# A change to a kernel

A Trainium2 kernel in raw Bass. Each change is traced through the code before it is run; then its result is given, and at the end why.

## The inputs

The reference program's inputs, by name, type and shape:

~~~text
L0_attn_x: float32 [4, 512, 512]
L0_attn_Wq: float32 [512, 2048]
L0_attn_Wk: float32 [512, 2048]
L0_attn_Wv: float32 [512, 2048]
L0_attn_Wproj: float32 [2048, 512]
L0_attn_q_rms_w: float32 [128]
L0_attn_k_rms_w: float32 [128]
L0_attn_subln_w: float32 [128]
L0_ffn_w_router: float32 [512, 8]
L0_ffn_w_fc: float32 [8, 512, 512]
L0_ffn_w_proj: float32 [8, 512, 512]
~~~

## The kernel

This version passes the check below. Parts that the changes do not touch are left out, as marked.

~~~python
from contextlib import ExitStack
import numpy as np
import concourse.bass as bass
from concourse import mybir
dt = mybir.dt
F32, F32R = dt.float32, dt.float32r
ALU = mybir.AluOpType
ACT = mybir.ActivationFunctionType
AX = mybir.AxisListType
P = 128
B, T, C = 4, 512, 512
H, D = 16, 128
EPS = 1e-5
NT = B * T // P
TB = T // P
CT = C // P
HG = 4
NHG = H // HG
GW = HG * D
MASKED = 1e30
E = 8
F = 512
FT = F // P
SLOT_TILES = 2 * NT + E - 1
REGION_TILES = NT + 1
SPARE_TILE = E * REGION_TILES
WB = 24
RAW = 8
W_ROUNDS = NHG * CT
def proj_block(s):
    return (s % 3) * CT + s // 3 if s < 3 * CT else s
def expert_block(e):
    return (CT + FT) * ((e + 2) % 3)
def one(ap):
# ... lines 35 to 41 stand in the diff
    with ctx:
        def sb(name, shape, dtype=F32):
            return ctx.enter_context(nc.sbuf_tensor(name, shape, dtype))
        dist = sb("dist", [P, T])
        slopes = sb("slopes", [P, H])
        qkw = sb("qkw", [P, 2])
        q_scale = sb("q_scale", [P, 1])
        half = sb("half", [P, HG])
        eps = sb("eps", [P, HG])
        x_raw = sb("x_raw", [P, 2, CT * P])
        x_hi = sb("x_hi", [P, 2, CT * P], F32R)
        x_lo = sb("x_lo", [P, 2, CT * P], F32R)
        kt_hi = sb("kt_hi", [P, 2, HG, T], F32R)
        kt_lo = sb("kt_lo", [P, 2, HG, T], F32R)
        vs = sb("vs", [P, 2, TB, GW])
        qt_hi = sb("qt_hi", [P, HG, P], F32R)
        qt_lo = sb("qt_lo", [P, HG, P], F32R)
        ksq = sb("ksq", [P, GW])
        qsq = sb("qsq", [P, GW])
# ... lines 61 to 67 stand in the diff
        prob_t = sb("prob_t", [P, T])
        small = sb("small", [P, 64])
        k_ms, q_ms, y_ms = small[:, 0:4], small[:, 4:8], small[:, 8:12]
        k_me, q_me, y_me = small[:, 12:16], small[:, 16:20], small[:, 20:24]
        k_r, q_r, y_r = small[:, 24:28], small[:, 28:32], small[:, 32:36]
        least = small[:, 36:40]
        row_sum = small[:, 40:48]
        sum_eps = small[:, 48:56]
        def ps(name):
            return ctx.enter_context(nc.psum_tensor(name, [P, GW], F32))
        k_ps, q_ps, v_ps = ps("k_ps"), ps("q_ps"), ps("v_ps")
        kt_ps, qt_ps = ps("kt_ps"), ps("qt_ps")
        score_ps, prob_ps, y_ps = ps("score_ps"), ps("prob_ps"), ps("y_ps")
        const_loaded = sem("const_loaded")
        x_loaded = [sem("x_loaded0"), sem("x_loaded1")]
        w_loaded, w_first = sem("w_loaded"), [sem(f"w_first{m}") for m in range(3)]
        w_rounded, w_ready = sem("w_rounded"), sem("w_ready")
        x_rounded, x_ready = sem("x_rounded"), sem("x_ready")
        k_projected, q_projected, v_projected = sem("k_projected"), sem("q_projected"), sem("v_projected")
        k_squared, q_squared, y_squared = sem("k_squared"), sem("q_squared"), sem("y_squared")
        k_summed, q_summed, y_summed = sem("k_summed"), sem("q_summed"), sem("y_summed")
        k_biased, q_biased, y_biased = sem("k_biased"), sem("q_biased"), sem("y_biased")
        k_rstd, q_rstd, y_rstd = sem("k_rstd"), sem("q_rstd"), sem("y_rstd")
# ... lines 91 to 97 left out
        y_stored = [sem("y_stored0"), sem("y_stored1")]
        set_up, scale_set, biases_set = sem("set_up"), sem("scale_set"), sem("biases_set")
        block = ctx.enter_context(nc.Block())
        its = NHG * B
# ... lines 102 to 107 left out
        last_it = its - 1
        @block.sync
        def _(sp):
            for b in range(2):
                sp.nop(nofuse=True).then_inc(y_stored[b], 16)
            first = w_all[0:CT, :, :].rearrange("c p (m j) -> m p c j", m=3)
            for m, at in FIRST[0:2]:
                sp.dma_start(w_raw[:, at:at + CT, :], first[m]).then_inc(w_first[m], 16)
                if m == 1:
                    sp.dma_start(x_raw[:, 0, :], x_t[0]).then_inc(x_loaded[0], 16)
            sp.dma_start(ident[:, :], ident_d).then_inc(const_loaded, 16)
            sp.dma_start(qkw[:, :], qk_w).then_inc(const_loaded, 16)
            sp.dma_start(dist[:, :], dist_d).then_inc(const_loaded, 16)
            sp.dma_start(slopes[:, :], slopes_d).then_inc(const_loaded, 16)
            sp.dma_start(x_raw[:, 1, :], x_t[1]).then_inc(x_loaded[1], 16)
            sp.dma_start(subln[:, :], subln_d).then_inc(y_first, 16)
            sp.wait_ge(w_ready, CT)
            sp.dma_start(w_raw[:, 0:CT, :], first[2]).then_inc(w_first[2], 16)
            for n in (2, 3):
                sp.wait_ge(x_ready, n - 1)
                sp.dma_start(x_raw[:, n % 2, :], x_t[n]).then_inc(x_loaded[n % 2], 16)
            def body(it, last):
                sp.wait_ge(w_ready, it * 3 + 3 * (CT - 1) + 1)
                sp.dma_start(w_raw[:, bass.ds(raw_block(it, 0), 3), :].rearrange("p m j -> p (m j)"),
                             rows_of(w_all[bass.ds(it + CT, 1), :, :])).then_inc(w_loaded, 16)
                for i in range(TB):
                    if last and i == 1:
                        sp.wait_ge(w_ready, last_it * 3 + 3 * CT)
                        sp.wait_ge(y_stored[1], 16 * (((NHG - 1) * NT + 1) // 2 + 2))
                        sp.dma_start(w_raw[:, CT:2 * CT, :], y_of_tile[0]).then_inc(y_first, 16)
                    if not last:
                        sp.wait_ge(x_ready, it * TB + i + 3)
                        sp.dma_start(x_raw[:, i % 2, :], rows_of(x_t[bass.ds((it * TB + i + 4) % NT, 1), :, :]))\
                            .then_inc(x_loaded[i % 2], 16)
                    sp.wait_ge(y_normed, it * TB + i + 1)
                    sp.dma_start(rows_of(y_scratch[bass.ds(it * TB + i, 1), :, :]),
                                 yn[:, i % 2, :]).then_inc(y_stored[i % 2], 16)
            with sp.Fori(0, last_it) as it:
                body(it, False)
# ... lines 147 to 154 stand in the diff
                act.wait_ge(projected, count)
                nc.scalar.activation(out[:, :], src[:, :], ACT.Square, scale=float(D) ** -0.5).then_inc(done, 1)
            def round_x(parity, loaded):
                act.wait_ge(x_loaded[parity], loaded)
                nc.scalar.activation(x_hi[:, parity, :], x_raw[:, parity, :], ACT.Copy).then_inc(x_rounded, 1)
            def round_k(parity, i, count):
                act.wait_ge(k_turned, count)
                nc.scalar.activation(
                    kt_hi[:, bass.ds(parity, 1), :, i * P:(i + 1) * P].rearrange("p a h t -> p (a h) t"),
                    kt_ps[:, :].rearrange("p (h t) -> p h t", h=HG), ACT.Copy).then_inc(k_rounded, 1)
            def round_q(count):
                act.wait_ge(q_turned, count)
                nc.scalar.activation(qt_hi[:, :, :], qt_ps[:, :].rearrange("p (h t) -> p h t", h=HG),
                                     ACT.Copy, scale=q_scale[:, 0:1]).then_inc(q_rounded, 1)
            def keep_v(parity, i, count):
                act.wait_ge(v_projected, count)
                nc.scalar.activation(one(vs[:, bass.ds(parity, 1), i, :]), v_ps[:, :], ACT.Copy)\
                    .then_inc(v_ready, 1)
            for m, at in FIRST:
                act.wait_ge(w_first[m], 16)
                if m == 1:
                    round_x(0, 16)
                for c in range(CT):
                    if m == 2:
                        act.wait_ge(w_ready, 2 * CT)
                    nc.scalar.activation(w_hi[:, w_block(0, m, c), :], w_raw[:, at + c, :], ACT.Copy)\
# ... lines 181 to 191 left out
            def body(it, last):
                for i in range(TB):
                    n = it * TB + i
                    width = P * (i + 1)
                    nxt, nxt_i = (it % 2, i + 1) if i < TB - 1 else ((it + 1) % 2, 0)
                    ahead = not (last and i == TB - 1)
                    def softmax(h):
                        act.wait_ge(logits_ready, n * HG + h + 1)
                        nc.scalar.activation(prob[:, 0:width], logit[:, 0:width], ACT.Exp, scale=-1.0,
                                             bias=least[:, h:h + 1],
                                             accum_out=row_sum[:, (i % 2) * HG + h:(i % 2) * HG + h + 1])\
                            .then_inc(probs_ready, 1)
                    def keep_prob_t(h):
                        act.wait_ge(probs_turned, n * HG + h + 1)
# ... lines 206 to 217 left out
                    if i < 3:
                        act.wait_ge(w_loaded, it * 16 + 16)
                        nc.scalar.activation(
                            one(w_hi[:, bass.ds(w_block((it // CT + 1) % 2, i, it % CT), 1), :]),
                            one(w_raw[:, bass.ds(raw_block(it, i), 1), :]), ACT.Copy).then_inc(w_rounded, 1)
# ... lines 223 to 232 left out
                    half_ = slice((i % 2) * HG, (i % 2 + 1) * HG)
                    act.wait_ge(probs_ready, n * HG + HG)
# ... lines 235 to 240 left out
        def _(pool):
# ... lines 242 to 246 left out
            def rstd_y(parity, count):
                rstd(y_ms, y_me, y_r, y_summed, y_biased, y_rstd, count, sum_eps[:, parity * HG:(parity + 1) * HG])
# ... lines 249 to 251 left out
            def body(it, last):
                for i in range(TB):
                    rstd_y((i + 1) % 2, it * TB + i + 1)
                    if not (last and i == TB - 1):
                        rstd_kq(it * TB + i + 2)
# ... lines 257 to 261 left out
            rstd_y(1, its * TB + 1)
        @block.vector
        def _(dve):
            def heads(ap):
                return ap.rearrange("p (h d) -> p h d", h=HG)
# ... lines 267 to 269 left out
            def normalise(out, src, r, ready, count, done):
                dve.wait_ge(ready, count)
                nc.vector.tensor_tensor(heads(out), heads(src[:, :]),
                                        r.unsqueeze(2).to_broadcast([P, HG, D]), ALU.mult).then_inc(done, 1)
# ... lines 274 to 282 left out
            def split_k(parity, i, count):
# ... lines 284 to 286 left out
                nc.vector.tensor_tensor(lo, kt_ps[:, :].rearrange("p (h t) -> p h t", h=HG), hi, ALU.subtract)\
# ... lines 288 to 292 left out
            for s, (m, at) in enumerate(FIRST):
                if m == 1:
                    split_x(0, 1)
                for c in range(CT):
                    dve.wait_ge(w_rounded, s * CT + c + 1)
                    blk = w_block(0, m, c)
                    nc.vector.tensor_tensor(w_lo[:, blk, :], w_raw[:, at + c, :], w_hi[:, blk, :],
                                            ALU.subtract).then_inc(w_ready, 1)
            dve.wait_ge(const_loaded, 64)
# ... lines 302 to 313 left out
            def set_biases(hg):
                for h in range(HG):
                    nc.vector.tensor_scalar(bias[:, h, :], dist[:, :], slopes[:, bass.ds(hg * HG + h, 1)], None,
                                            ALU.mult).then_inc(biases_set, 1)
                dve.wait_ge(biases_set, hg * HG + HG)
                dve.nop(nofuse=True)
            def body(hg, b, last):
                it = hg * B + b
                for i in range(TB):
                    n = it * TB + i
                    width = P * (i + 1)
                    nxt, nxt_i = (it % 2, i + 1) if i < TB - 1 else ((it + 1) % 2, 0)
                    ahead = not (last and i == TB - 1)
                    def logits(h):
                        dve.wait_ge(scored, n * HG + h + 1)
# ... lines 329 to 335 left out
                    dve.wait_ge(y_stored[i % 2], it * 32 + 16 * (i // 2 + 1))
                    normalise(yn[:, i % 2, :], y_ps, y_r, y_rstd, n + 1, y_normed)
# ... lines 338 to 353 left out
                    if i < 3:
                        dve.wait_ge(w_rounded, it * 3 + 3 * CT + i + 1)
                        blk = w_block((hg + 1) % 2, i, b)
                        nc.vector.tensor_tensor(
                            one(w_lo[:, bass.ds(blk, 1), :]), one(w_raw[:, bass.ds(raw_block(it, i), 1), :]),
                            one(w_hi[:, bass.ds(blk, 1), :]), ALU.subtract).then_inc(w_ready, 1)
            with dve.Fori(0, NHG - 1) as hg:
# ... lines 361 to 363 left out
            set_biases(NHG - 1)
            with dve.Fori(0, B - 1) as b:
                body(NHG - 1, b, False)
            body(NHG - 1, B - 1, True)
            row_means(ysq, y_ms, y_squared, its * TB + 1, y_summed)
            dve.wait_ge(y_stored[0], 16 * (its * TB // 2 + 1))
            normalise(yn[:, 0, :], y_ps, y_r, y_rstd, its * TB + 1, y_normed)
        @block.tensor
        def _(pe):
            def project(out, m, x_buf, parity, first=0, last=3 * CT):
                for s in range(first, last):
                    c, part = divmod(s, 3)
                    xs = (x_hi, x_hi, x_lo)[part][:, x_buf, c * P:(c + 1) * P]
                    ws = one((w_hi, w_lo, w_hi)[part][:, bass.ds(w_block(parity, m, c), 1), :])
                    mm = nc.tensor.matmul(out[:, :], xs, ws, start=(s == 0), stop=(s == 3 * CT - 1))
                return mm
            def turn(out, src, done):
                for h in range(HG):
                    mm = nc.tensor.transpose(out[:, h * P:(h + 1) * P], src[:, h * D:(h + 1) * D], ident[:, :])
# ... lines 383 to 385 left out
            for s, ((m, _at), out, done) in enumerate(zip(FIRST, (k_ps, q_ps, v_ps),
# ... lines 387 to 391 left out
            pe.wait_ge(const_loaded, 64)
# ... lines 393 to 396 left out
            def body(it, last):
                for i in range(TB):
                    n = it * TB + i
                    now = it % 2
                    xb = (i + 1) % 2
                    wp = (it // B) % 2 if i < TB - 1 else ((it + 1) // B) % 2
                    width = P * (i + 1)
                    ahead = not (last and i == TB - 1)
                    def score(h):
                        for part in range(3):
                            qs = (qt_hi, qt_hi, qt_lo)[part][:, h, :]
                            ks = (kt_hi, kt_lo, kt_hi)[part]
                            keys = ks[:, bass.ds(now, 1), h, 0:width]
                            keys = keys.to_broadcast([P, 2, P]) if i == 0 else one(keys)
                            mm = nc.tensor.matmul(score_ps[:, 0:max(width, 2 * P)], qs, keys,
                                                  start=(part == 0), stop=(part == 2))
                        mm.then_inc(scored, 1)
                    def turn_probs(h):
                        pe.wait_ge(probs_ready, n * HG + h + 1)
                        for j in range(i + 1):
                            mm = nc.tensor.transpose(prob_ps[:, j * P:(j + 1) * P], prob[:, j * P:(j + 1) * P],
                                                     ident[:, :])
                        mm.then_inc(probs_turned, 1)
                    def attend(h):
                        pe.wait_ge(prob_t_ready, n * HG + h + 1)
# ... lines 422 to 430 left out
                    if ahead:
                        pe.wait_ge(x_ready, n + 2)
                        if i == TB - 1:
# ... lines 434 to 438 left out
                        project(q_ps, 0, xb, wp).then_inc(q_projected, 1)
                    pe.wait_ge(v_ready, n + 1)
                    pe.wait_ge(y_normed, n + 1)
                    attend(0)
                    turn_probs(1)
                    score(2)
                    if ahead:
                        pe.wait_ge(k_normed, n + 2)
                        turn(kt_ps, kn, k_turned)
                        project(v_ps, 2, xb, wp, 0, 4)
                    attend(1)
                    turn_probs(2)
                    score(3)
                    if ahead:
                        project(v_ps, 2, xb, wp, 4, 8)
                        pe.wait_ge(q_normed, n + 2)
                        turn(qt_ps, qn, q_turned)
                    attend(2)
                    turn_probs(3)
                    if ahead:
                        project(v_ps, 2, xb, wp, 8, 12).then_inc(v_projected, 1)
                    attend(3).then_inc(y_done, 1)
# ... lines 461 to 466 stand in the diff
    with engine.Fori(1, NT // 2 - 1) as half:
        for b in range(2):
            step(half * 2 + b, b, half)
    for s in (NT - 2, NT - 1):
# ... lines 471 to 477 stand in the diff
    ctx = ExitStack()
    with ctx:
        def sb(name, shape, dtype=F32):
            return ctx.enter_context(nc.sbuf_tensor(name, shape, dtype))
        w_r = sb("w_r", [P, CT, E])
        before = sb("before", [P, P])
        experts = sb("experts", [P, E])
        run = sb("run", [P, E])
        y_raw = sb("y_raw", [P, 2, NHG, GW])
        yt_hi = sb("yt_hi", [P, NHG, GW], F32R)
        yt_lo = sb("yt_lo", [P, NHG, GW], F32R)
        x_nat = sb("x_nat", [P, 2, C])
        res = sb("res", [P, C])
        stats = sb("stats", [P, 6])
        mean_var = sb("mean_var", [P, 2])
        var_eps = sb("var_eps", [P, 1])
        rstd = sb("rstd", [P, 1])
        half = sb("half2", [P, 1])
        eps = sb("eps2", [P, 1])
        x1_t = sb("x1_t", [P, C])
        ones = sb("ones", [P, P])
        floors = sb("floors", [P, E * NT])
        tiles = sb("tiles", [P, SLOT_TILES * E])
# ... lines 501 to 510 left out
        choice = sb("choice", [P, 2])
        taken = sb("taken", [P, 2, E])
        both = sb("both", [P, E])
        next_slot = sb("next_slot", [P, E])
        pick = sb("pick", [P, 2, E])
        slot_f = sb("slot_f", [P, 2])
        def ps(name):
            return ctx.enter_context(nc.psum_tensor(name, [P, C], F32))
        turn_ps = [ps(f"turn_ps{g}") for g in range(NHG)]
        out_ps = [ps("out_ps0"), ps("out_ps1")]
        x1_ps, router_ps = ps("x1_ps"), ps("router_ps")
        rank_ps, total_ps = router_ps[:, E:2 * E], router_ps[:, 2 * E:3 * E]
        const_loaded, table_step = sem("p_const_loaded"), sem("table_step")
        wp_loaded, wp_rounded, wp_ready = sem("wp_loaded"), sem("wp_rounded"), sem("wp_ready")
        y_loaded = [sem("y_loaded0"), sem("y_loaded1")]
        x_loaded = [sem("xn_loaded0"), sem("xn_loaded1")]
        set_up = sem("p_set_up")
        y_turned, yt_rounded, yt_ready = sem("y_turned"), sem("yt_rounded"), sem("yt_ready")
        projected, summed, stats_done = sem("projected"), sem("res_summed"), sem("stats_done")
        var_ready, var_biased, rstd_ready = sem("var_ready"), sem("var_biased"), sem("rstd_ready")
        x1_ready, x1_turned, x1_t_ready = sem("x1_ready"), sem("x1_turned"), sem("x1_t_ready")
        x1_kept = sem("x1_kept")
        routed, logits_kept, best_found = sem("routed"), sem("logits_kept"), sem("best_found")
        best_placed, chosen, taken_set = sem("best_placed"), sem("chosen"), sem("taken_set")
        both_ready, ranked, run_ready = sem("both_ready"), sem("ranked"), sem("run_ready")
        next_ready, picked, slot_summed = sem("next_ready"), sem("picked"), sem("slot_summed")
        slots_ready, we_loaded = sem("slots_ready"), sem("we0_loaded")
        block = ctx.enter_context(nc.Block())
        y_tiles = y_scratch[1:1 + NHG * NT, :, :].rearrange("(g t) p c -> t p g c", g=NHG)
        x_tiles = x_d.rearrange("(t p) c -> t p c", p=P)
        LAST = NHG - 1
        def tile_of(tiles, t):
            return tiles[t] if isinstance(t, int) else rows_of(tiles[bass.ds(t, 1), :, :])
        @block.sync
        def _(sp):
            def load_y(t, b):
                src = y_tiles[t] if isinstance(t, int) else \
                    y_tiles[bass.ds(t, 1), :, :, :].rearrange("o p g c -> (o p) g c")
                sp.dma_start(y_raw[:, b, :, :], src).then_inc(y_loaded[b], 16)
            def load_x(t, b):
                sp.dma_start(x_nat[:, b, :], tile_of(x_tiles, t)).then_inc(x_loaded[b], 16)
            sp.dma_start(w_raw[:, 0:CT, :], w_last).then_inc(wp_loaded, 16)
            load_y(1, 1)
# ... lines 554 to 562 stand in the diff
                    sp.nop(nofuse=True)
                    load_x(s + 1, 1 - b)
            token_steps(sp, step)
            sp.wait_ge(ends_known, 1)
            pad(sp, 0)
        @block.scalar
        def _(act):
            def round_y(g, count):
                act.wait_ge(y_turned, count)
                nc.scalar.activation(yt_hi[:, g, :], turn_ps[g][:, :], ACT.Copy, scale=subln[:, 0:1])\
                    .then_inc(yt_rounded, 1)
            def keep_x1(t, b):
                act.wait_ge(x1_turned, t + 1)
# ... lines 576 to 584 stand in the diff
            act.wait_ge(wp_loaded, 16)
            for h in range(HG):
                nc.scalar.activation(w_hi[:, proj_block(LAST * HG + h), :], w_raw[:, h, :], ACT.Copy)\
                    .then_inc(wp_rounded, 1)
            def step(s, b, h):
                for g in range(NHG):
                    if not (isinstance(s, int) and s == NT - 1):
                        round_y(g, s * NHG + NHG + g + 1)
                    if g == 1 and not before_step(s, 1):
                        keep_x1(s - 1, 1 - b)
            token_steps(act, step)
# ... lines 596 to 617 stand in the diff
                pool.wait_ge(var_biased, t + 1)
                nc.gpsimd.tensor_tensor(rstd[:, :], var_eps[:, :], half[:, :], ALU.pow).then_inc(rstd_ready, 1)
            def dispatch(t, b):
                pool.wait_ge(slots_ready, t + 1)
                pool.nop(nofuse=True)
                for j in range(2):
                    pool.indirect_dma_start(slots_x, bass.IndirectOffsetOnAxis(ap=slot_now[:, b, j:j + 1], axis=0),
                                            x1_now[:, b, :], None).then_inc(dispatched[b], 16)
# ... lines 626 to 631 stand in the diff
            token_steps(pool, step)
            inverse_std(NT - 1)
            dispatch(NT - 2, 0)
            dispatch(NT - 1, 1)
        @block.vector
        def _(dve):
            def split_y(g, count):
                dve.wait_ge(yt_rounded, count)
                nc.vector.scalar_tensor_tensor(yt_lo[:, g, :], turn_ps[g][:, :], subln[:, 0:1],
                                               yt_hi[:, g, :], ALU.mult, ALU.subtract).then_inc(yt_ready, 1)
            def add_residual(t, b, loaded):
                dve.wait_ge(projected, t + 1)
                dve.wait_ge(x_loaded[b], loaded)
                nc.vector.tensor_tensor(res[:, :], out_ps[b][:, :], x_nat[:, b, :], ALU.add).then_inc(summed, 1)
                dve.wait_ge(summed, t + 1)
                nc.vector.bn_stats(stats[:, :], res[:, :]).then_inc(stats_done, 1)
                dve.wait_ge(stats_done, t + 1)
                dve.nop(nofuse=True)
# ... lines 650 to 655 stand in the diff
                nc.vector.tensor_scalar(x1_now[:, b, :], res[:, :], mean_var[:, 0:1], rstd[:, 0:1],
                                        ALU.subtract, ALU.mult).then_inc(x1_ready, 1)
            def choose(t):
                dve.wait_ge(routed, t + 1)
                nc.vector.tensor_copy(logits[:, :], router_ps[:, 0:E]).then_inc(logits_kept, 1)
                dve.wait_ge(logits_kept, t + 1)
                dve.nop(nofuse=True)
                nc.vector.max(best[:, :], logits[:, :]).then_inc(best_found, 1)
                dve.wait_ge(best_found, t + 1)
                dve.nop(nofuse=True)
                nc.vector.max_index(best_at[:, :], best[:, :], logits[:, :]).then_inc(best_placed, 1)
                out = gap[:, t:t + 1] if isinstance(t, int) else gap[:, bass.ds(t, 1)]
                nc.vector.tensor_tensor(out, best[:, 1:2], best[:, 0:1], ALU.subtract)
                dve.wait_ge(best_placed, t + 1)
                nc.vector.tensor_copy(choice[:, :], best_at[:, 0:2]).then_inc(chosen, 1)
                dve.wait_ge(chosen, t + 1)
                nc.vector.tensor_tensor(taken[:, :, :], experts[:, :].unsqueeze(1).to_broadcast([P, 2, E]),
                                        choice[:, :].unsqueeze(2).to_broadcast([P, 2, E]), ALU.is_equal)\
                    .then_inc(taken_set, 1)
                dve.wait_ge(taken_set, t + 1)
                nc.vector.tensor_tensor(both[:, :], taken[:, 0, :], taken[:, 1, :], ALU.add).then_inc(both_ready, 1)
            def place(t, b):
                dve.wait_ge(ranked, t + 1)
                dve.wait_ge(run_ready, t + 1)
                nc.vector.tensor_tensor(next_slot[:, :], rank_ps, run[:, :], ALU.add).then_inc(next_ready, 1)
                nc.vector.tensor_tensor(run[:, :], total_ps, run[:, :], ALU.add).then_inc(run_ready, 1)
# ... lines 682 to 688 left out
                nc.vector.tensor_copy(slot_now[:, b, :], slot_f[:, :]).then_inc(slots_ready, 1)
                out = slot[:, t, :] if isinstance(t, int) else one(slot[:, bass.ds(t, 1), :])
                nc.vector.tensor_copy(out, slot_f[:, :])
            def slot_tables():
# ... lines 693 to 698 left out
                nc.vector.tensor_copy(run_i[:, :], run[:, :]).then_inc(ends_known, 1)
                then(nc.vector.tensor_tensor(over[:, :, :], run[:, :].unsqueeze(2).to_broadcast([P, E, NT]),
                                             floors[:, :].rearrange("p (e t) -> p e t", e=E), ALU.is_gt))
# ... lines 702 to 704 left out
                tile_numbers = tiles[:, :].rearrange("p (k e) -> p k e", e=E)
# ... lines 706 to 717 left out
                nc.vector.tensor_copy(bases[:, :], floors[:, :].rearrange("p (e t) -> p e t", e=E)[:, :, 0])
# ... lines 719 to 722 left out
            dve.wait_ge(y_first, 32)
            for g in range(NHG):
                split_y(g, g + 1)
            for h in range(HG):
                dve.wait_ge(wp_rounded, h + 1)
                blk = proj_block(LAST * HG + h)
                nc.vector.tensor_tensor(w_lo[:, blk, :], w_raw[:, h, :], w_hi[:, blk, :],
                                        ALU.subtract).then_inc(wp_ready, 1)
            dve.wait_ge(const_loaded, 96)
            dve.nop(nofuse=True).then_inc(run_ready, 1)
            def step(s, b, h):
                turning = not (isinstance(s, int) and s == NT - 1)
# ... lines 735 to 738 left out
                if turning:
                    split_y(0, s * NHG + NHG + 1)
                if not before_step(s, 1):
                    layernorm(s - 1, 1 - b, None if before_step(s, 3) else 32 * h - 32 + 32 * b)
                if turning:
                    split_y(1, s * NHG + NHG + 2)
                    split_y(2, s * NHG + NHG + 3)
                if not before_step(s, 1):
                    choose(s - 1)
                if turning:
                    split_y(3, s * NHG + NHG + 4)
# ... lines 750 to 757 left out
        def _(pe):
            def turn_y(src, g):
                for h in range(HG):
                    mm = nc.tensor.transpose(turn_ps[g][:, h * P:(h + 1) * P],
                                             src[:, h * P:(h + 1) * P], ident[:, :])
                mm.then_inc(y_turned, 1)
            def project(b, g):
                for h in range(HG):
                    for part in range(3):
                        ys = (yt_hi, yt_hi, yt_lo)[part][:, g, h * P:(h + 1) * P]
                        ws = (w_hi, w_lo, w_hi)[part][:, proj_block(g * HG + h), :]
                        mm = nc.tensor.matmul(out_ps[b][:, :], ys, ws, start=(g == h == part == 0),
                                              stop=(g == NHG - 1 and h == HG - 1 and part == 2))
                return mm
            def turn_x1(t, b):
                pe.wait_ge(x1_ready, t + 1)
                for c in range(CT):
                    mm = nc.tensor.transpose(x1_ps[:, c * P:(c + 1) * P], x1_now[:, b, c * P:(c + 1) * P], ident[:, :])
                mm.then_inc(x1_turned, 1)
            def route(t):
                pe.wait_ge(x1_t_ready, t + 1)
                for c in range(CT):
                    mm = nc.tensor.matmul(router_ps[:, 0:E], x1_t[:, c * P:(c + 1) * P], w_r[:, c, :],
                                          start=(c == 0), stop=(c == CT - 1))
                mm.then_inc(routed, 1)
            def rank(t):
                pe.wait_ge(both_ready, t + 1)
                nc.tensor.matmul(rank_ps, before[:, :], both[:, :], start=True, stop=True)
                nc.tensor.matmul(total_ps, ones[:, :], both[:, :], start=True, stop=True).then_inc(ranked, 1)
            pe.wait_ge(y_first, 32)
            for g in range(NHG):
                turn_y(w_raw[:, CT + g, :], g)
            def step(s, b, h):
                for g in range(NHG):
                    pe.wait_ge(yt_ready, s * NHG + g + 1)
                    if before_step(s, 1) and g == LAST:
                        pe.wait_ge(wp_ready, HG)
                    mm = project(b, g)
                    if g == NHG - 1:
                        mm.then_inc(projected, 1)
                    if not (isinstance(s, int) and s == NT - 1):
# ... lines 799 to 801 left out
                    if not before_step(s, 1):
                        if g == 1:
                            turn_x1(s - 1, 1 - b)
                        if g == 2:
                            if before_step(s, 2):
                                pe.wait_ge(const_loaded, 96)
# ... lines 808 to 815 left out
def expert_phase(nc, sem, w_experts, slots_x, slots_y, out_d, tables, shared):
    ident, w_raw, w_hi, w_lo, x1, x1_now, gap, slot, slot_now, we_split, dispatched = shared
    run_i, end_i, n_tiles, bases, owner, from_tile, zeros, ends_known, tables_known, pad = tables
    ctx = ExitStack()
    with ctx:
        def sb(name, shape, dtype=F32):
            return ctx.enter_context(nc.sbuf_tensor(name, shape, dtype))
# ... lines 823 to 828 left out
        xs = sb("xs", [P, 2, C])
        xt_hi = sb("xt_hi", [P, 2, C], F32R)
        xt_lo = sb("xt_lo", [P, 2, C], F32R)
# ... lines 832 to 835 left out
        yo = sb("yo", [P, 2, C])
        GB = RAW // 2
        acc = sb("acc", [P, C])
        res = sb("res3", [P, 2, C])
# ... lines 840 to 845 left out
        fin = sb("fin", [P, 2, C])
        def ps(name):
            return ctx.enter_context(nc.psum_tensor(name, [P, C], F32))
# ... lines 849 to 853 left out
        we_loaded = sem("we_loaded")
# ... lines 855 to 870 left out
        def slot_steps(engine, slot_step):
            with engine.Fori(0, LOOPED) as pair:
# ... lines 873 to 876 left out
        def more(k, ahead):
            return (k if isinstance(k, int) else 2 * LOOPED - 1) + ahead < SLOT_TILES
        @block.sync
        def _(sp):
            for b in range(2):
                sp.nop(nofuse=True).then_inc(yo_stored[b], 16)
            def load(k, b):
                at = sp.value_load(from_tile[0:1, k:k + 1] if isinstance(k, int) else from_tile[0:1, bass.ds(k, 1)],
# ... lines 885 to 900 left out
            def slot_step(k, b, h):
# ... lines 902 to 909 left out
                out = y_slots[k] if isinstance(k, int) else rows_of(y_slots[bass.ds(k, 1), :, :])
# ... lines 911 to 920 left out
        def _(pool):
            def load_and_split(e, end):
                blk = expert_block(e)
                src = w_experts[e] if isinstance(e, int) else rows_of(w_experts[bass.ds(e, 1), :, :])
                if end is not None:
                    pool.dma_start(w_raw[:, :, :].rearrange("p s f -> p (s f)"), src).then_inc(we_loaded, 16)
                    pool.wait_ge(down_done, end)
                    pool.nop(nofuse=True)
                hi = w_hi[:, blk:blk + WT, :] if isinstance(e, int) else w_hi[:, bass.ds(blk, WT), :]
                pool.dma_start(hi.rearrange("p s f -> p (s f)"), src).then_inc(we_loaded, 16)
                if end is None:
                    pool.dma_start(w_raw[:, :, :].rearrange("p s f -> p (s f)"), src).then_inc(we_loaded, 16)
                pool.wait_ge(we_loaded, 32 * e)
                for s in range(WT):
                    hi, lo = (w[:, blk + s, :] if isinstance(e, int) else one(w[:, bass.ds(blk + s, 1), :])
                              for w in (w_hi, w_lo))
                    nc.gpsimd.tensor_tensor(lo, w_raw[:, s, :], hi, ALU.subtract).then_inc(we_split, 1)
# ... lines 938 to 947 left out
            def gather(t):
                if t >= GB:
                    pool.wait_ge(summed, t - GB + 1)
                for j in range(2):
                    pool.indirect_dma_start(w_raw[:, t % GB * 2 + j, :], None, slots_y,
# ... lines 953 to 993 left out
        def _(dve):
# ... lines 995 to 1042 left out
            for t in range(NT):
                b = t % 2
                dve.wait_ge(gathered[t % GB], 32 * (t // GB + 1))
                nc.vector.scalar_tensor_tensor(acc[:, :], w_raw[:, t % GB * 2, :], gate[:, 0, t:t + 1],
                                               x1[:, t, :], ALU.mult, ALU.add).then_inc(acc_done, 1)
                dve.wait_ge(acc_done, t + 1)
                nc.vector.scalar_tensor_tensor(res[:, b, :], w_raw[:, t % GB * 2 + 1, :], gate[:, 1, t:t + 1],
# ... lines 1050 to 1058 left out
        def _(pe):
            def turn_x(b, loaded):
                pe.wait_ge(xs_loaded[b], loaded)
                for c in range(CT):
                    mm = nc.tensor.transpose(xt_ps[b][:, c * P:(c + 1) * P], xs[:, b, c * P:(c + 1) * P], ident[:, :])
                mm.then_inc(xs_turned, 1)
            def times(out, b, hi, lo, first_block):
                for c in range(CT):
                    for part in range(3):
                        a = (hi, hi, lo)[part][:, b, c * P:(c + 1) * P]
                        w = one((w_hi, w_lo, w_hi)[part][:, bass.ds(first_block + c, 1), :])
                        mm = nc.tensor.matmul(out[:, :], a, w, start=(c == part == 0), stop=(c == CT - 1 and part == 2))
                return mm
            def load_owner(k):
                at = owner[0:1, k:k + 1] if isinstance(k, int) else owner[0:1, bass.ds(k, 1)]
                return pe.value_load(at, min_val=0, max_val=E - 1)
            def up(b, e, count):
                pe.wait_ge(xt_ready, count)
                pe.wait_ge(we_split, WT * e + WT)
                times(h_ps[b], b, xt_hi, xt_lo, expert_block(e)).then_inc(up_done, 1)
# ... lines 1079 to 1082 left out
            def slot_step(k, b, h):
                pe.wait_ge(hid_ready, k + 2)
                for c in range(FT):
                    mm = nc.tensor.transpose(ht_ps[b][:, c * P:(c + 1) * P], hid[:, b, c * P:(c + 1) * P], ident[:, :])
                mm.then_inc(hid_turned, 1)
                if more(k, 1):
                    up(1 - b, load_owner(k + 1), k + 2)
                if more(k, 2):
                    turn_x(b, h * 16 + 32)
                e = load_owner(k)
                pe.wait_ge(ht_ready, k + 1)
                times(ye_ps[b], b, ht_hi, ht_lo, expert_block(e) + CT).then_inc(down_done, 1)
            slot_steps(pe, slot_step)
def build(nc, a, out_d):
    y_scratch = nc.dram_tensor("y_scratch", [NHG * NT + 1, P, GW], F32).ap()
    slots_x = nc.dram_tensor("slots_x", [(SPARE_TILE + 1) * P, C], F32).ap()
    slots_y = nc.dram_tensor("slots_y", [SLOT_TILES * P, C], F32).ap()
    ctx = ExitStack()
    with ctx:
        def sem(name):
            return ctx.enter_context(nc.semaphore(name))
        def sb(name, shape, dtype=F32):
            return ctx.enter_context(nc.sbuf_tensor(name, shape, dtype))
        w_raw = sb("w_raw", [P, RAW, GW])
        w_hi = sb("w_hi", [P, WB, GW], F32R)
# ... lines 1108 to 1116 stand in the diff
        def pad(engine, e):
            if e == E:
                at = SPARE_TILE * P
                rows = slots_x[at:at + P, :]
            else:
                at = engine.value_load(run_i[0:1, e:e + 1], min_val=0, max_val=(SPARE_TILE - 1) * P)
                rows = slots_x[bass.ds(at, P), :]
            engine.dma_start(rows, zeros[:, :]).then_inc(padded[e > 0], 16)
        pad.done = padded
        tables = (run_i,
                  sb("end_i", [P, E], dt.int32),
                  sb("n_tiles", [P, E]),
                  sb("bases", [P, E]),
                  sb("owner", [P, SLOT_TILES], dt.int32),
# ... lines 1131 to 1142 stand in the diff
def layout(inputs):
    x = np.ascontiguousarray(inputs["L0_attn_x"]).reshape(B * T, C)
    row, col = np.arange(P)[:, None], np.arange(T)[None, :]
    dist = (T - P + row - col).astype(np.float32)
    dist[dist < 0] = MASKED
    slopes = np.array([2.0 ** (-(i + 1) / 2) for i in range(H)], np.float32)
    def rows(v):
        return np.ascontiguousarray(np.broadcast_to(np.asarray(v, np.float32).reshape(1, -1), (P, np.size(v))))
    qkv = np.stack([np.asarray(inputs["L0_attn_W" + m]).reshape(CT, P, NHG, GW) for m in "qkv"])
    proj = np.asarray(inputs["L0_attn_Wproj"]).reshape(NHG * HG, P, C)
    w_all = np.concatenate([qkv.transpose(3, 1, 2, 0, 4).reshape(W_ROUNDS, P, 3 * GW),
                            proj[:3 * CT].reshape(CT, 3, P, C).transpose(0, 2, 1, 3).reshape(CT, P, 3 * C)])
    experts = np.concatenate([np.asarray(inputs["L0_ffn_w_fc"]).reshape(E, CT, P, F),
                              np.asarray(inputs["L0_ffn_w_proj"]).reshape(E, FT, P, C)], axis=1)
    bases = np.arange(E) * REGION_TILES * P
    floors = bases[:, None] + np.concatenate([[-1], P * np.arange(1, NT)])[None, :]
    return {
        "x_t": np.ascontiguousarray(x.reshape(NT, P, CT, P).transpose(0, 3, 2, 1)).reshape(NT, P, CT * P),
        "x": x,
        "w_all": np.ascontiguousarray(w_all),
        "w_last": np.ascontiguousarray(proj[3 * CT:].transpose(1, 0, 2)),
        "w_experts": np.ascontiguousarray(experts.transpose(0, 2, 1, 3)).reshape(E, P, (CT + FT) * F),
        "qk_w": np.ascontiguousarray(np.stack([inputs["L0_attn_q_rms_w"], inputs["L0_attn_k_rms_w"]], axis=1)),
        "subln_w": np.ascontiguousarray(inputs["L0_attn_subln_w"]).reshape(D, 1),
        "w_router": np.ascontiguousarray(inputs["L0_ffn_w_router"]),
        "ident": np.eye(P, dtype=np.float32), "dist": dist, "slopes": rows(slopes),
        "before": np.triu(np.ones((P, P), np.float32), 1),
        "experts": rows(np.arange(E)), "bases": rows(bases), "floors": rows(floors),
        "tiles": rows(np.repeat(np.arange(SLOT_TILES), E)),
    }
def kernel(**inputs):
# ... lines 1174 to 1178 left out
    out_d = nc.dram_tensor("out", [B * T, C], F32, kind="ExternalOutput").ap()
    build(nc, aps, out_d)
    result = run_bass_kernel_spmd(nc, [{f"in_{n}": v for n, v in arrays.items()}], core_ids=[0])
    return result.results[0]["out"].reshape(B, T, C)
~~~

## The check

Each version is built for the chip and then run in the instruction-level simulator with its race detector on. The run must end, and the outputs must be finite and agree with the reference within bounds. A version can fail by a data race, a semaphore race, a deadlock, NaN or inf, wrong values, a read of memory that it has not written, or a refusal by the build. The simulator fills memory that was never written with NaN and refuses most reads of bytes that still belong to an earlier tile.

## Change 1, to the kernel above

~~~diff
--- before.py
+++ after.py
@@ -35,7 +35,7 @@
     return ap.rearrange("p o c -> p (o c)")
 def rows_of(ap):
     return ap.rearrange("o p c -> (o p) c")
-def attention_phase(nc, sem, x_t, w_all, qk_w, consts, y_scratch, ident, w_raw, w_hi, w_lo, y_first, subln_d, subln):
+def attention_phase(nc, sem, x_t, w_all, qk_w, consts, y_scratch, ident, w_raw, w_hi, w_lo, y_first, subln_d, subln, yn):
     ident_d, dist_d, slopes_d = consts
     y_of_tile = y_scratch[1:1 + NHG * NT, :, :].rearrange("(g t) p c -> t p g c", g=NHG)
     ctx = ExitStack()
@@ -61,7 +61,6 @@
         ysq = sb("ysq", [P, GW])
         kn = sb("kn", [P, GW])
         qn = sb("qn", [P, GW])
-        yn = sb("yn", [P, 2, GW])
         bias = sb("bias", [P, HG, T])
         logit = sb("logit", [P, T])
         prob = sb("prob", [P, T])
@@ -147,8 +146,6 @@
             body(last_it, True)
             sp.wait_ge(y_normed, its * TB + 1)
             sp.dma_start(y_scratch[its * TB, :, :], yn[:, 0, :]).then_inc(y_stored[0], 16)
-            sp.wait_ge(y_stored[0], 16 * (its * TB // 2 + 2))
-            sp.wait_ge(y_stored[1], 16 * (its * TB // 2 + 1))
         @block.scalar
         def _(act):
             def square(out, src, projected, count, done):
@@ -461,6 +458,10 @@
             with pe.Fori(0, last_it) as it:
                 body(it, False)
             body(last_it, True)
+    def wait_for_y(engine):
+        engine.wait_ge(y_stored[0], 16 * (its * TB // 2 + 2))
+        engine.wait_ge(y_stored[1], 16 * (its * TB // 2 + 1))
+    return wait_for_y
 def token_steps(engine, step):
     for s in (0, 1):
         step(s, s, 0)
@@ -471,7 +472,7 @@
         step(s, s % 2, s // 2)
 def before_step(s, limit):
     return isinstance(s, int) and s < limit
-def residual_phase(nc, sem, y_scratch, w_last, subln, y_first, x_d, w_router, route_consts, w_experts,
+def residual_phase(nc, sem, y_scratch, w_last, subln, y_first, wait_for_y, x_d, w_router, route_consts, w_experts,
                    slots_x, tables, shared):
     ident, w_raw, w_hi, w_lo, x1, x1_now, gap, slot, slot_now, we_split, dispatched = shared
     run_i, end_i, n_tiles, bases, owner, from_tile, zeros, ends_known, tables_known, pad = tables
@@ -554,9 +555,14 @@
             load_x(0, 0)
             load_x(1, 1)
             load_y(2, 0)
+            sp.dma_start(w_r[:, :, :], w_router.rearrange("(c p) e -> p c e", p=P)).then_inc(const_loaded, 16)
+            for dst, src in zip((before, experts, run, floors, tiles), route_consts):
+                sp.dma_start(dst[:, :], src).then_inc(const_loaded, 16)
             def step(s, b, h):
                 if not before_step(s, 1) and not (isinstance(s, int) and s >= NT - 2):
                     sp.wait_ge(y_turned, s * NHG + NHG)
+                    if isinstance(s, int) and s == NT - 3:
+                        wait_for_y(sp)
                     load_y(s + 2, b)
                 if not before_step(s, 1) and not (isinstance(s, int) and s == NT - 1):
                     sp.wait_ge(summed, s)
@@ -576,9 +582,6 @@
                 nc.scalar.activation(x1_t[:, :], x1_ps[:, :], ACT.Copy).then_inc(x1_t_ready, 1)
                 out = x1[:, t, :] if isinstance(t, int) else one(x1[:, bass.ds(t, 1), :])
                 nc.scalar.activation(out, x1_now[:, b, :], ACT.Copy).then_inc(x1_kept, 1)
-            act.dma_start(w_r[:, :, :], w_router.rearrange("(c p) e -> p c e", p=P)).then_inc(const_loaded, 16)
-            for dst, src in zip((before, experts, run, floors, tiles), route_consts):
-                act.dma_start(dst[:, :], src).then_inc(const_loaded, 16)
             act.wait_ge(y_first, 32)
             for g in range(NHG):
                 round_y(g, g + 1)
@@ -596,22 +599,22 @@
             keep_x1(NT - 1, 1)
         @block.gpsimd
         def _(pool):
-            first = expert_block(0)
-            for m in range(2):
-                part = slice(first + m * CT, first + (m + 1) * CT)
+            def load_expert(m):
+                part = slice(expert_block(0) + m * CT, expert_block(0) + (m + 1) * CT)
                 src = w_experts[0, :, m * CT * F:(m + 1) * CT * F].rearrange("p (c f) -> p c f", c=CT)
-                raw = (1 - m) * CT
-                if m == 0:
-                    pool.wait_ge(y_turned, NHG)
-                else:
-                    pool.wait_ge(wp_ready, HG)
                 pool.dma_start(w_hi[:, part, :], src).then_inc(we_loaded, 16)
-                pool.dma_start(w_raw[:, raw:raw + CT, :], src).then_inc(we_loaded, 16)
+                pool.dma_start(w_raw[:, (1 - m) * CT:(2 - m) * CT, :], src).then_inc(we_loaded, 16)
+            def split_expert(m):
                 pool.wait_ge(we_loaded, 32 * m + 32)
                 for c in range(CT):
-                    blk = first + m * CT + c
-                    nc.gpsimd.tensor_tensor(w_lo[:, blk, :], w_raw[:, raw + c, :], w_hi[:, blk, :],
+                    blk = expert_block(0) + m * CT + c
+                    nc.gpsimd.tensor_tensor(w_lo[:, blk, :], w_raw[:, (1 - m) * CT + c, :], w_hi[:, blk, :],
                                             ALU.subtract).then_inc(we_split, 1)
+            pool.wait_ge(y_turned, NHG)
+            load_expert(0)
+            pool.wait_ge(wp_ready, HG)
+            load_expert(1)
+            split_expert(0)
             def inverse_std(t):
                 pool.wait_ge(var_ready, t + 1)
                 nc.gpsimd.tensor_tensor(var_eps[:, :], mean_var[:, 1:2], eps[:, :], ALU.add).then_inc(var_biased, 1)
@@ -626,6 +629,8 @@
             def step(s, b, h):
                 if not before_step(s, 1):
                     inverse_std(s - 1)
+                if isinstance(s, int) and s == 1:
+                    split_expert(1)
                 if not before_step(s, 2):
                     dispatch(s - 2, b)
             pool.wait_ge(set_up, 4)
@@ -650,6 +655,8 @@
                 nc.vector.bn_aggr(mean_var[:, :], stats[:, :]).then_inc(var_ready, 1)
             def layernorm(t, b, sent):
                 dve.wait_ge(rstd_ready, t + 1)
+                if isinstance(t, int) and t == 0:
+                    wait_for_y(dve)
                 if sent is not None:
                     dve.wait_ge(x1_kept, t - 1)
                     dve.wait_ge(dispatched[b], sent)
@@ -1108,9 +1115,10 @@
         w_lo = sb("w_lo", [P, WB, GW], F32R)
         ident = sb("ident", [P, P])
         subln = sb("subln", [P, 1])
+        x1_now = sb("x1_now", [P, 2, C])
         y_first = sem("y_first")
-        attention_phase(nc, sem, a["x_t"], a["w_all"], a["qk_w"], (a["ident"], a["dist"], a["slopes"]),
-                        y_scratch, ident, w_raw, w_hi, w_lo, y_first, a["subln_w"], subln)
+        wait_for_y = attention_phase(nc, sem, a["x_t"], a["w_all"], a["qk_w"], (a["ident"], a["dist"], a["slopes"]),
+                                     y_scratch, ident, w_raw, w_hi, w_lo, y_first, a["subln_w"], subln, x1_now)
         run_i = sb("run_i", [P, E], dt.int32)
         zeros = sb("zeros", [P, C])
         padded = [sem("padded0"), sem("padded_all")]
@@ -1131,12 +1139,12 @@
                   sb("from_tile", [P, SLOT_TILES], dt.int32),
                   zeros, sem("ends_known"), sem("tables_known"), pad)
         shared = (ident, w_raw, w_hi, w_lo,
-                  sb("x1", [P, NT, C]), sb("x1_now", [P, 2, C]),
+                  sb("x1", [P, NT, C]), x1_now,
                   sb("gap", [P, NT]),
                   sb("slot", [P, NT, 2]),
                   sb("slot_now", [P, 2, 2], dt.uint32),
                   sem("we_split"), [sem("dispatched0"), sem("dispatched1")])
-        residual_phase(nc, sem, y_scratch, a["w_last"], subln, y_first, a["x"], a["w_router"],
+        residual_phase(nc, sem, y_scratch, a["w_last"], subln, y_first, wait_for_y, a["x"], a["w_router"],
                        (a["before"], a["experts"], a["bases"], a["floors"], a["tiles"]), a["w_experts"], slots_x,
                        tables, shared)
         expert_phase(nc, sem, a["w_experts"], slots_x, slots_y, out_d, tables, shared)
~~~

### Trace

1. The hunks, in order.
 - `attention_phase` gains a parameter `yn`, and its own `yn = sb("yn", [P, 2, GW])` goes.
 - The two final sync waits on `y_stored[0]` and `y_stored[1]` leave the attention block. They come back as the closure `wait_for_y(engine)`.
 - `residual_phase` receives that closure.
 - On sync, the six constant loads (`w_r`, `before`, `experts`, `run`, `floors`, `tiles`) now follow `load_y(2, 0)`. `wait_for_y(sp)` is called under `s == NT - 3`. The scalar queue loses the six loads.
 - On gpsimd, the expert-0 loop becomes `load_expert` and `split_expert`, touching `w_hi` blocks 16..23, `w_raw`, `w_lo`, `we_loaded` and `we_split`. Part 1 is split in step 1.
 - On vector, `wait_for_y(dve)` is added in `layernorm` for `t == 0`.
 - In `build`, `x1_now` is allocated before attention and passed as `yn`.

2. Shape and space. `x1_now` is `[P, 2, C]` F32 and `yn` was `[P, 2, GW]`, with C = GW = 512, so the indexing `yn[:, i % 2, :]` fits. Attention drops 4096 bytes per partition and `build` holds the same 4096 earlier, so the peak in attention is unchanged. The residual phase held `x1_now` already. No growth.

3. Which stores are still in flight when attention ends? Each `y_stored` starts at 16 from a nop. The last vector wait on slot 0 is `16 * (64 // 2 + 1)` = 528, which is the nop plus 32 even stores (0..62). Slot 1 at the last trip, i = 3, waits for 15*32 + 32 = 512, the nop plus 31 odd stores (1..61). So only `y_scratch[63]` (slot 1) and `y_scratch[64]` (slot 0) may be open. The final targets in `wait_for_y` are 16*34 = 544 (nop plus 33 stores) and 16*33 = 528 (nop plus 32). Both can be reached and both are full counts. The semaphores come from the `sem` of `build`, whose context outlives the phase.

4. Can the residual phase overwrite `yn` under those two stores? The first write is in `layernorm(0, 0, None)`, called in step 1 with t = 0, a Python int. There `wait_for_y(dve)` stands ahead of `nc.vector.tensor_scalar(x1_now[:, b, :], ...)`. Both slots are covered before any write. Closed by that line.

5. Can the residual phase read `y_scratch[63]` or `[64]` too early? These are g = 3, t = 14 and t = 15. `load_y(14)` comes at s = 12 and `load_y(15)` at s = 13. The wait is guarded by `isinstance(s, int) and s == NT - 3`, that is 13. `token_steps` gives ints 0, 1, 14 and 15, while `engine.Fori(1, NT // 2 - 1)` runs half = 1..6, covering steps 2..13 with a register. The guard is therefore never true, and `wait_for_y(sp)` is never emitted.

6. Does another path order those reads? Sync runs `sp.wait_ge(summed, s)` in each step before the next one. Before `load_y(14)` it has passed summed >= 11, before `load_y(15)` summed >= 12. Those increments come from `add_residual(10)` and `add_residual(11)` on vector, issued after `layernorm(0)` and its wait on `y_stored`. The full store counts thus precede both loads through vector's in-order stream. The dead guard does no harm. The earlier loads, tiles 1, 2 and 3, reach at most index 52, whose store was complete before vector's last waits in attention.

7. The constants on sync. One load plus five gives 6 * 16 = 96, matching `dve.wait_ge(const_loaded, 96)` and the tensor engine's `pe.wait_ge(const_loaded, 96)`. Both wait for the whole total, so completion order is immaterial. No wait stands in front of the loads on sync, so no cycle forms. Closed.

8. Expert 0, memory first. For m = 0 the raw slice is `w_raw[:, 4:8, :]`, holding y tile 0, and `pool.wait_ge(y_turned, NHG)` follows its last transpose. For m = 1 it is `w_raw[:, 0:4, :]`, released by `pool.wait_ge(wp_ready, HG)`, the last subtraction that reads it. `expert_block(0)` = 16, so blocks 16..23 lie clear of `proj_block`, which stays within 0..15. The `w_lo` indices equal the old ones.

9. Expert 0, deadlock. `wp_ready` reaches 4 from vector after `wp_rounded`, which scalar produces from `wp_loaded`. None of these printed waits needs gpsimd. `split_expert(1)` in step 1 comes after `inverse_std(0)` and waits for 64, which four DMAs deliver. No cycle.

10. Expert 0, the count. The old order was: load 0 (two DMAs), wait 32, split 0, then load 1 (two more), wait 64. When the wait for 32 ran, only two DMAs had been issued. The new order is `load_expert(0)`, wait on `wp_ready`, `load_expert(1)`, then `split_expert(0)` with `pool.wait_ge(we_loaded, 32)`. Now four DMAs, each adding 16 to `we_loaded`, can be in flight at that wait.

11. Does anything tie the first 32 to the first pair? Between the pairs there is only the wait on `wp_ready`, which says nothing about DMA completion. The Trainium skill, page "DMA: Bandwidth & Descriptors", says that each of the 16 engines posts its own +1, that DMAs through one queue are not ordered at completion, and that two in-flight DMAs on one semaphore can let the earlier one's wait pass before its data has landed. Example: 16 from `w_hi` 0, 10 from `w_raw` 0 and 6 from `w_hi` 1 make 32 while six engines of `w_raw[:, 4:8, :]` are open. `nc.gpsimd.tensor_tensor(w_lo[:, blk, :], w_raw[:, (1 - m) * CT + c, :], ...)` would then read unfinished bytes.

12. Is the later wait for 64 sound? It is the full total of all four, and it guards part 1 properly, but it comes after split 0 and cannot cover it. The passing code keeps `w_first` as one semaphore per m and `x_loaded` as one per parity where loads overlap, consistent with this rule.

13. Weighing. The handoff of `yn` holds, and the unemitted sync wait is covered by `summed`. The fault met is the wait `we_loaded >= 32`, which increments of either pair can meet. The ambiguity is in the program order itself, so it is present on every schedule. The unordered read of `w_raw` and `w_hi` is its consequence. A semaphore race is the expected first report, with a data race on the same bytes as the lesser alternative.

Verdict before the run: it fails with a semaphore race (chance of passing: 6 in 100).

### Result

The version failed with a semaphore race.

~~~text
SemaphoreRace: Pool (I-3022) waits for semaphore $191 we0_loaded >= 32, which can be met by Pool (I-3016) (incremented it to 16), Pool (I-3017) (incremented it to 32) and also by Pool (I-3019) (incremented it to 48), Pool (I-3020) (incremented it to 64): on hardware the wait may pass after either.
~~~

## Trying a fix

Steps 10 and 11 found this: I-3016 and I-3017 are the pair of `load_expert(0)`, I-3019 and I-3020 that of `load_expert(1)`, and I-3022 is the wait for 32 in `split_expert(0)`. Each part needs its own semaphore; waiting for 64 would delay part 0.

~~~diff
--- before.py
+++ after.py
@@ -536,5 +536,5 @@
         both_ready, ranked, run_ready = sem("both_ready"), sem("ranked"), sem("run_ready")
         next_ready, picked, slot_summed = sem("next_ready"), sem("picked"), sem("slot_summed")
-        slots_ready, we_loaded = sem("slots_ready"), sem("we0_loaded")
+        slots_ready, we_loaded = sem("slots_ready"), [sem("we0_loaded0"), sem("we0_loaded1")]
         block = ctx.enter_context(nc.Block())
         y_tiles = y_scratch[1:1 + NHG * NT, :, :].rearrange("(g t) p c -> t p g c", g=NHG)
@@ -603,8 +603,8 @@
                 part = slice(expert_block(0) + m * CT, expert_block(0) + (m + 1) * CT)
                 src = w_experts[0, :, m * CT * F:(m + 1) * CT * F].rearrange("p (c f) -> p c f", c=CT)
-                pool.dma_start(w_hi[:, part, :], src).then_inc(we_loaded, 16)
-                pool.dma_start(w_raw[:, (1 - m) * CT:(2 - m) * CT, :], src).then_inc(we_loaded, 16)
+                pool.dma_start(w_hi[:, part, :], src).then_inc(we_loaded[m], 16)
+                pool.dma_start(w_raw[:, (1 - m) * CT:(2 - m) * CT, :], src).then_inc(we_loaded[m], 16)
             def split_expert(m):
-                pool.wait_ge(we_loaded, 32 * m + 32)
+                pool.wait_ge(we_loaded[m], 32)
                 for c in range(CT):
                     blk = expert_block(0) + m * CT + c
~~~

Each semaphore now receives exactly two increments of 16, and its wait for 32 is the full total, so the other part cannot meet it. Both loads still precede the first split. One more semaphore is needed; 191 leaves likely room under 256 for those of `expert_phase`. The remaining risk is a fault hidden behind this one, chiefly in the `yn` handoff, where vector's wait and `summed` should order the accesses. Chance of passing: 88 in 100.

The patched version passed the check.

The pass bears out the cause, and the patch cures the fault: 32 is now the full total of each semaphore. It gives up none of the change and costs one semaphore. That 191 "leaves likely room under 256" was a guess at left-out lines of `expert_phase`; the build accepted the count. The run tested the `yn` handoff only together with the rest, and the patched version was not run on a chip.

## Why change 1 failed

The deciding rule is in the Trainium skill's DMA page: the engines of a DMA post their +1 separately, so two DMAs in flight on one semaphore can fill each other's count. Before the change, the wait stood between the two pairs, so its value was the total of all the increments issued by then. By that page a chip can be harmed too: `tensor_tensor` may read bytes that have not landed.

The trace in hindsight. Steps 10 and 11 hold and decided the case. The example 16 + 10 + 6 = 32 recounts correctly. Step 12 is right that 64 is the full total and comes too late for part 0.

Steps 5 and 6 found that the guard `s == NT - 3` is never true, because step 13 runs inside the `Fori`, and judged it harmless through `summed`. The patched version keeps that guard and passed the simulator, so the judgement stands there. Step 6 names tiles 1 to 3 and leaves 4 to 13 unstated; these reach at most index 1 + 48 + 13 = 62, and the vector waits of step 3 cover every store up to that one.

To carry over. When a change issues a second group of DMAs before the wait on the first, and both increment one semaphore, check whether the first wait's value is still the total of everything that may be in flight; if it is smaller, and nothing else orders the second group's increments after those of the first, the later group can meet it.
